# A change to a kernel

A Trainium2 kernel in raw Bass. Each change is traced through the code before it is run; then its result is given, and at the end why.

## The kernel

This version passes the check below.

~~~python
import concourse.bass as bass
from concourse import mybir
from contextlib import ExitStack
BATCH = 2048
P = 128
NUM_TABLES = 26
F = NUM_TABLES + 1
FM = F - 1
PAIRS = F * FM // 2
LOOKED_UP = (4, 5, 6, 10, 23, 24)
GATHERED = tuple(f for f in range(NUM_TABLES) if f not in LOOKED_UP)
ORDER = (0,) + tuple(1 + f for f in GATHERED + LOOKED_UP)
X = len(LOOKED_UP)
NG = len(GATHERED)
ROWS = 1000
KT = 8
KP = ROWS // KT
B = 32
TILES = 4
GROUPS = BATCH // (P * TILES)
ALL_TILES = GROUPS * TILES
GS = P * TILES
QUADS = P // 4
DUO_SAMPLES = 2 * P
CHUNKS = ((0, 1, 2), (3, 4, 5))
HALF = 2
TB = 4
NB = -(-NG // TB)
BATCH_SIZES = tuple(min(TB, NG - b * TB) for b in range(NB))
QB = 4
GB = QUADS // QB
ZC = [(c, min(P, PAIRS - c)) for c in range(0, PAIRS, P)]
PAIR_AT = [sum(FM - k for k in range(i)) for i in range(F)]
H1, H2 = 512, 256
H1C, H2C = H1 // P, H2 // P
USE_DENSE = H1C
USE_L2 = USE_DENSE + 1
USE_L3 = USE_L2 + H2C
USES = USE_L3 + 1
assert USES % 2 == 0 and NB % 2 == 1 and sum(len(c) for c in CHUNKS) == X
def counts(value):
    return not isinstance(value, int) or value > 0
def dlrm_kernel(nc, dense, ids_tiles, ids_rows, gathered_tables, looked_up_tables, w1, b1, w2, b2, w3,
                identity_c, row_numbers_c, out):
    f32 = mybir.dt.float32
    f32r = mybir.dt.float32r
    i32 = mybir.dt.int32
    ALU = mybir.AluOpType
    RELU = mybir.ActivationFunctionType.Relu
    ctx = ExitStack()
    with ctx:
        def sb(name, shape, dt=f32):
            return ctx.enter_context(nc.sbuf_tensor(name, shape, dt))
        def bank(name):
            return ctx.enter_context(nc.psum_tensor(name, [P, 512], f32))
        def sem(name):
            return ctx.enter_context(nc.semaphore(name))
        identity = sb("identity", [P, P])
        row_numbers = sb("row_numbers", [KP, KT])
        indices = sb("indices", [P, TILES, NUM_TABLES], i32)
        ids = [sb(f"ids{h}", [P, HALF, DUO_SAMPLES], i32) for h in range(2)]
        rows = sb("rows", [P, 2, NG, P])
        dense_rows = sb("dense_rows", [P, 2, P])
        table_hi = sb("table_hi", [KP, X, KT * P], f32r)
        table_lo = sb("table_lo", [KP, X, KT * P], f32r)
        onehot = sb("onehot", [KP, 2, KT, DUO_SAMPLES], f32r)
        rows_t = sb("rows_t", [P, TILES, QUADS, 4, B])
        dots = sb("dots", [P, QUADS, FM])
        turned = sb("turned", [P, FM, B])
        pairs = sb("pairs", [P, PAIRS])
        pairs_t = sb("pairs_t", [P, len(ZC), GS])
        dense_t = sb("dense_t", [P, GS])
        h1_t = sb("h1_t", [P, H1C, GS])
        h2_t = sb("h2_t", [P, H2C, GS])
        w1_sb = sb("w1_sb", [P, 1 + len(ZC), H1])
        w2_sb = sb("w2_sb", [P, H1C, H2])
        w3_sb = sb("w3_sb", [P, H2C])
        b1_sb = sb("b1_sb", [P, H1C])
        b2_sb = sb("b2_sb", [P, H2C])
        y_sb = sb("y_sb", [P, ALL_TILES])
        w1_dense2 = pairs_t[:, 2, :]
        staged = [h1_t[0:KP, 0:2, :].rearrange("p c n -> p (c n)"),
                  h1_t[0:KP, 2:4, :].rearrange("p c n -> p (c n)"),
                  pairs_t[0:KP, 0:2, :].rearrange("p c n -> p (c n)")]
        STAGED = len(staged)
        transpose_banks = [bank(f"transpose_bank{i}") for i in range(2)]
        lookup_banks = [bank(f"lookup_bank{i}") for i in range(2)]
        dots_banks = [bank(f"dots_bank{i}") for i in range(2)]
        layer_banks = [bank(f"layer_bank{i}") for i in range(2)]
        identity_loaded = sem("identity_loaded")
        numbers_loaded = sem("numbers_loaded")
        weights_loaded = sem("weights_loaded")
        table_staged = [sem(f"table_staged{s}") for s in range(STAGED)]
        hi_made = sem("hi_made")
        lo_made = sem("lo_made")
        memory_cleared = sem("memory_cleared")
        dense_weights_summed = sem("dense_weights_summed")
        indices_loaded = [sem(f"indices_loaded{t}") for t in range(TILES)]
        ids_loaded = [sem(f"ids_loaded{h}") for h in range(2)]
        dense_loaded = sem("dense_loaded")
        gathers_begun = sem("gathers_begun")
        gathered = [[sem(f"gathered{s}_{b}") for b in range(NB)] for s in range(2)]
        onehot_made = sem("onehot_made")
        looked_up = sem("looked_up")
        lookup_stored = sem("lookup_stored")
        transposed = sem("transposed")
        transposed_stored = sem("transposed_stored")
        dense_stored = sem("dense_stored")
        dots_done = sem("dots_done")
        dots_stored_act = sem("dots_stored_act")
        dots_stored_dve = sem("dots_stored_dve")
        dots_turned = sem("dots_turned")
        pairs_packed = sem("pairs_packed")
        pairs_transposed = sem("pairs_transposed")
        pairs_t_stored = sem("pairs_t_stored")
        layer_done = sem("layer_done")
        layer_stored = sem("layer_stored")
        out_stored = sem("out_stored")
        def looked_up_before(g, t, k=0):
            return (g * 2 + t // 2) * X + (len(CHUNKS[0]) if t % 2 else 0) + k
        def lookup_slot(t, k):
            return looked_up_before(0, t, k) % 2
        def uses_before(g, t):
            return 2 + (g * 2 + t // 2) * USES
        SHIFTS = (-1, -2, USES - 2, USES - 3)
        def after(g, t):
            return (g, t + 1) if t + 1 < TILES else (g + 1, 0)
        BESIDE = ((2, 3), (4,), (), ())
        LAST = (GROUPS - 1, TILES - 1)
        block = ctx.enter_context(nc.Block())
        @block.sync
        def _(sp):
            def load_indices(g, t):
                tile = g * TILES + t
                if counts(tile - 3):
                    sp.wait_ge(transposed, (tile - 3) * NB)
                sp.dma_start(indices[:, t, :], ids_tiles[bass.ds(tile, 1), :, :].rearrange("a p f -> p (a f)")
                             ).then_inc(indices_loaded[t], 16)
            def load_dense(g, t):
                duo = g * 2 + t // 2
                if counts(duo):
                    sp.wait_ge(dense_stored, duo)
                sp.dma_start(dense_rows[:],
                             dense[bass.ds(duo * DUO_SAMPLES, DUO_SAMPLES), :].rearrange("(t p) d -> p t d", p=P)
                             ).then_inc(dense_loaded, 16)
            def load_ids(g, t, h):
                tables = CHUNKS[t % 2][h * HALF:(h + 1) * HALF]
                before = looked_up_before(g, t)
                made = before if h else before - len(CHUNKS[(t + 1) % 2]) + HALF
                if counts(made):
                    sp.wait_ge(onehot_made, made)
                sp.dma_start(ids[h][:, 0:len(tables), :],
                             ids_rows[tables[0]:tables[-1] + 1,
                                      bass.ds(g * GS + (t // 2) * DUO_SAMPLES, DUO_SAMPLES)]
                             .partition_broadcast(P)).then_inc(ids_loaded[h], 16)
            def load_tile(g, t):
                load_indices(g, t)
                load_ids(g, t, 0)
                load_ids(g, t, 1)
            def stage_table(x):
                s = x % STAGED
                if x >= STAGED:
                    sp.wait_ge(lo_made, x - STAGED + 1)
                full = KP // 16 * 16
                src = looked_up_tables[x].rearrange("(p k) d -> p (k d)", k=KT)
                sp.dma_start(staged[s][0:full, :], src[0:full, :]).then_inc(table_staged[s], 16)
                sp.dma_start(staged[s][full:KP, :], src[full:KP, :]).then_inc(table_staged[s], 16)
            load_indices(0, 0)
            stage_table(0)
            load_ids(0, 0, 0)
            sp.dma_start(row_numbers[:], row_numbers_c).then_inc(numbers_loaded, 16)
            stage_table(1)
            sp.dma_start(identity[:], identity_c).then_inc(identity_loaded, 16)
            load_dense(0, 0)
            stage_table(2)
            load_ids(0, 0, 1)
            stage_table(3)
            stage_table(4)
            load_indices(0, 1)
            stage_table(5)
            load_ids(0, 1, 0)
            sp.dma_start(w1_sb[:, 0, :], w1[0:P, :]).then_inc(weights_loaded, 16)
            sp.dma_start(w1_dense2, w1[P:2 * P, :]).then_inc(weights_loaded, 16)
            for c, (at, n) in enumerate(ZC):
                sp.dma_start(w1_sb[0:n, 1 + c, :], w1[2 * P + at:2 * P + at + n, :]).then_inc(weights_loaded, 16)
            sp.dma_start(w2_sb[:], w2.rearrange("(c p) n -> p c n", p=P)).then_inc(weights_loaded, 16)
            sp.dma_start(w3_sb[:], w3).then_inc(weights_loaded, 16)
            sp.dma_start(b1_sb[:], b1).then_inc(weights_loaded, 16)
            sp.dma_start(b2_sb[:], b2).then_inc(weights_loaded, 16)
            load_indices(0, 2)
            load_ids(0, 1, 1)
            load_ids(0, 2, 0)
            load_ids(0, 2, 1)
            load_dense(0, 2)
            load_tile(0, 3)
            with sp.Fori(1, GROUPS) as g:
                for t in range(TILES):
                    load_tile(g, t)
                    if t % 2 == 0:
                        load_dense(g, t)
        WEIGHT_LOADS = 2 + len(ZC) + 4
        @block.gpsimd
        def _(pool):
            def gather_tile(g, t):
                tile = g * TILES + t
                pool.wait_ge(indices_loaded[t], (g + 1) * 16)
                if counts(tile - 1):
                    pool.wait_ge(transposed, (tile - 1) * NB)
                pool.sem_inc(gathers_begun, 1)
                for n, f in enumerate(GATHERED):
                    nc.gpsimd.indirect_dma_start(
                        rows[:, t % 2, n, :], None, gathered_tables[n],
                        bass.IndirectOffsetOnAxis(indices[:, t, f:f + 1], 0)
                    ).then_inc(gathered[t % 2][n // TB], 16)
            for t in range(TILES):
                gather_tile(0, t)
            with pool.Fori(1, GROUPS) as g:
                for t in range(TILES):
                    gather_tile(g, t)
        @block.tensor
        def _(pe):
            def transpose_pairs(g, t, stored, bank=0):
                tile = g * TILES + t
                pe.wait_ge(pairs_packed, tile + 1)
                pe.wait_ge(transposed_stored, stored)
                for c, (at, n) in enumerate(ZC):
                    last = nc.tensor.transpose(transpose_banks[bank][0:n, c * P:(c + 1) * P],
                                               pairs[:, at:at + n], identity[:])
                last.then_inc(pairs_transposed, 1)
            def transpose_features(g, t, b):
                tile = g * TILES + t
                if b == 0:
                    if counts(tile):
                        pe.wait_ge(transposed_stored, tile * NB)
                elif b == 1:
                    if counts(tile - 1):
                        pe.wait_ge(pairs_t_stored, tile - 1)
                else:
                    pe.wait_ge(transposed_stored, tile * NB + b - 1)
                pe.wait_ge(gathered[t % 2][b], (g * 2 + t // 2 + 1) * 16 * BATCH_SIZES[b])
                into = transpose_banks[(b + 1) % 2]
                for i in range(BATCH_SIZES[b]):
                    last = nc.tensor.transpose(into[:, i * P:(i + 1) * P], rows[:, t % 2, b * TB + i, :],
                                               identity[:])
                last.then_inc(transposed, 1)
            def transpose_dense(duo, bank):
                pe.wait_ge(dense_loaded, (duo + 1) * 16)
                for t in range(2):
                    last = nc.tensor.transpose(layer_banks[bank][:, t * P:(t + 1) * P], dense_rows[:, t, :],
                                               identity[:])
                last.then_inc(layer_done, 1)
            def look_up(g, t, k):
                x = CHUNKS[t % 2][k]
                before = looked_up_before(g, t, k)
                pe.wait_ge(onehot_made, before + 1)
                if counts(before - 1):
                    pe.wait_ge(lookup_stored, before - 1)
                s = lookup_slot(t, k)
                if isinstance(before, int) and before < X:
                    pe.wait_ge(lo_made, x + 1)
                for n in range(KT):
                    for half in (table_hi, table_lo):
                        last = nc.tensor.matmul(lookup_banks[s][:, 0:DUO_SAMPLES],
                                                half[:, x, n * P:(n + 1) * P], onehot[:, s, n, :],
                                                start=(n == 0 and half is table_hi),
                                                stop=(n == KT - 1 and half is table_lo))
                last.then_inc(looked_up, 1)
            def dot_products(g, t):
                tile = g * TILES + t
                pe.wait_ge(transposed_stored, (tile + 1) * NB)
                pe.wait_ge(dense_stored, g * 2 + t // 2 + 1)
                pe.wait_ge(lookup_stored, (g * 2 + t // 2 + 1) * X)
                for i in range(GB):
                    if counts(tile * GB + i - 1):
                        pe.wait_ge(dots_stored_act, tile * GB + i - 1)
                        pe.wait_ge(dots_stored_dve, tile * GB + i - 1)
                    for b in range(QB):
                        quad = rows_t[:, t, i * QB + b, :, :]
                        last = nc.tensor.matmul(dots_banks[i % 2][0:3 * B + FM, b * 4 * FM:(b + 1) * 4 * FM],
                                                quad.rearrange("p j f -> p (j f)")[:, 1:1 + 3 * B + FM],
                                                quad[:, :, 0:FM], start=True, stop=True)
                    last.then_inc(dots_done, 1)
            def step(g, t, layer_3_of=None):
                transpose_features(g, t, 0)
                transpose_features(g, t, 1)
                for k in range(len(CHUNKS[(t + 1) % 2])):
                    look_up(*after(g, t), k)
                    for b in BESIDE[k]:
                        transpose_features(g, t, b)
                    if k == 0 and layer_3_of is not None:
                        layer_3(*layer_3_of)
            def layer_1(g, t, outputs, n=DUO_SAMPLES, shift=0):
                before = uses_before(g, t)
                at = t * P
                for m in outputs:
                    pe.wait_ge(layer_stored, before + shift + m - 1)
                    into = layer_banks[(shift + m) % 2][:, 0:n]
                    nc.tensor.matmul(into, w1_sb[:, 0, m * P:(m + 1) * P], dense_t[:, at:at + n],
                                     start=True, stop=False)
                    for c, (_, k) in enumerate(ZC):
                        last = nc.tensor.matmul(into, w1_sb[0:k, 1 + c, m * P:(m + 1) * P],
                                                pairs_t[0:k, c, at:at + n], start=False,
                                                stop=(c == len(ZC) - 1))
                    last.then_inc(layer_done, 1)
            def layer_2(g, t, n=DUO_SAMPLES, shift=0):
                pe.wait_ge(layer_stored, uses_before(g, t) + shift + USE_L2)
                at = t * P
                for m in range(H2C):
                    into = layer_banks[(shift + USE_L2 + m) % 2][:, 0:n]
                    for c in range(H1C):
                        last = nc.tensor.matmul(into, w2_sb[:, c, m * P:(m + 1) * P], h1_t[:, c, at:at + n],
                                                start=(c == 0), stop=(c == H1C - 1))
                    last.then_inc(layer_done, 1)
            def layer_3(g, t, n=DUO_SAMPLES, shift=0):
                pe.wait_ge(layer_stored, uses_before(g, t) + shift + USE_L3)
                at = t * P
                into = layer_banks[(shift + USE_L3) % 2]
                for a in range(n // P):
                    for c in range(H2C):
                        last = nc.tensor.matmul(into[:, a:a + 1], h2_t[:, c, at + a * P:at + (a + 1) * P],
                                                w3_sb[:, c:c + 1], start=(c == 0), stop=(c == H2C - 1))
                last.then_inc(layer_done, 1)
            def finish_layer_1(g, t):
                layer_1(g, t, (H1C - 1,))
                pe.wait_ge(layer_stored, uses_before(g, t) + USE_DENSE - 1)
                transpose_dense(g * 2 + t // 2 + 2, USE_DENSE % 2)
            for k in range(len(CHUNKS[0])):
                look_up(0, 0, k)
            pe.wait_ge(identity_loaded, 16)
            transpose_dense(0, 0)
            step(0, 0)
            pe.wait_ge(memory_cleared, 2)
            dot_products(0, 0)
            step(0, 1)
            transpose_pairs(0, 0, 2 * NB - 1)
            dot_products(0, 1)
            transpose_dense(1, 1)
            step(0, 2)
            pe.wait_ge(weights_loaded, WEIGHT_LOADS * 16)
            pe.wait_ge(dense_weights_summed, 1)
            with pe.Fori(0, GROUPS - 1) as g:
                T = g * TILES
                transpose_pairs(g, 1, (T + 3) * NB - 1)
                dot_products(g, 2)
                pe.wait_ge(pairs_t_stored, T + 2)
                layer_1(g, 0, range(H1C - 1))
                step(g, 3)
                finish_layer_1(g, 0)
                transpose_pairs(g, 2, (T + 4) * NB - 1)
                dot_products(g, 3)
                layer_2(g, 0)
                step(g + 1, 0, layer_3_of=(g, 0))
                transpose_pairs(g, 3, (T + 5) * NB - 1)
                dot_products(g + 1, 0)
                pe.wait_ge(pairs_t_stored, T + 4)
                layer_1(g, 2, range(H1C - 1))
                step(g + 1, 1)
                finish_layer_1(g, 2)
                transpose_pairs(g + 1, 0, (T + 6) * NB - 1)
                dot_products(g + 1, 1)
                layer_2(g, 2)
                step(g + 1, 2, layer_3_of=(g, 2))
            g, t = LAST
            batches_before = (ALL_TILES - 1) * NB
            transpose_pairs(g, 1, batches_before - 1)
            dot_products(g, 2)
            transpose_features(g, t, 0)
            transpose_features(g, t, 1)
            pe.wait_ge(pairs_t_stored, ALL_TILES - 2)
            layer_1(g, 0, range(H1C))
            transpose_features(g, t, 2)
            layer_2(g, 0, shift=SHIFTS[0])
            transpose_features(g, t, 3)
            layer_3(g, 0, shift=SHIFTS[0])
            transpose_pairs(g, 2, batches_before + NB - 2, bank=1)
            pe.wait_ge(pairs_t_stored, ALL_TILES - 1)
            transpose_features(g, t, NB - 1)
            dot_products(g, t)
            layer_1(g, 2, range(H1C), n=P, shift=SHIFTS[0])
            layer_2(g, 2, n=P, shift=SHIFTS[1])
            layer_3(g, 2, n=P, shift=SHIFTS[1])
            transpose_pairs(g, t, ALL_TILES * NB)
            pe.wait_ge(pairs_t_stored, ALL_TILES)
            layer_1(g, t, range(H1C), n=P, shift=SHIFTS[2])
            layer_2(g, t, n=P, shift=SHIFTS[3])
            layer_3(g, t, n=P, shift=SHIFTS[3])
        ACT_BLOCKS = ((0, 1, 2), (0, 1))
        DVE_BLOCKS = ((3,), (2, 3))
        def dots_block(i, j):
            return dots_banks[i % 2][B * j:B * j + FM, 0:QB * 4 * FM].rearrange(
                "p (b j f) -> p b j f", j=4, f=FM)[:, :, j, :]
        @block.scalar
        def _(act):
            def store_look_up(g, t, k):
                s = lookup_slot(t, k)
                act.wait_ge(looked_up, looked_up_before(g, t, k) + 1)
                pair = rows_t[:, t - t % 2:t - t % 2 + 2, :, :, 1 + NG + CHUNKS[t % 2][k]]
                nc.scalar.copy(pair.rearrange("p a q j -> p a j q"),
                               lookup_banks[s][:, 0:DUO_SAMPLES].rearrange("p (a j q) -> p a j q", a=2, j=4)
                               ).then_inc(lookup_stored, 1)
            def store_features(g, t, b):
                into = transpose_banks[(b + 1) % 2]
                act.wait_ge(transposed, (g * TILES + t) * NB + b + 1)
                at, n = 1 + b * TB, BATCH_SIZES[b]
                nc.scalar.copy(rows_t[:, t, :, :, at:at + n].rearrange("p q j f -> p f j q"),
                               into[:, 0:n * P].rearrange("p (f j q) -> p f j q", f=n, j=4)
                               ).then_inc(transposed_stored, 1)
            def store_dense(t, use, bank):
                act.wait_ge(layer_done, use + 1)
                src = layer_banks[bank][:, 0:DUO_SAMPLES]
                nc.scalar.copy(rows_t[:, t:t + 2, :, :, 0].rearrange("p t q j -> p t j q"),
                               src.rearrange("p (t j q) -> p t j q", t=2, j=4)).then_inc(dense_stored, 1)
                nc.scalar.copy(dense_t[:, t * P:t * P + DUO_SAMPLES], src).then_inc(layer_stored, 1)
            def step(g, t, layer_3_of=None):
                store_features(g, t, 0)
                store_features(g, t, 1)
                for k in range(len(CHUNKS[(t + 1) % 2])):
                    store_look_up(*after(g, t), k)
                    for b in BESIDE[k]:
                        store_features(g, t, b)
                    if k == 0 and layer_3_of is not None:
                        store_layer_3(*layer_3_of)
            def store_dots(g, t):
                tile = g * TILES + t
                if counts(tile):
                    act.wait_ge(dots_turned, tile)
                for i in range(GB):
                    act.wait_ge(dots_done, tile * GB + i + 1)
                    for j in ACT_BLOCKS[i % 2]:
                        last = nc.scalar.copy(dots[B * j:B * j + FM, i * QB:(i + 1) * QB, :], dots_block(i, j))
                    last.then_inc(dots_stored_act, 1)
            def store_layer_1(g, t, outputs, n=DUO_SAMPLES, shift=0):
                before = uses_before(g, t)
                at = t * P
                for m in outputs:
                    act.wait_ge(layer_done, before + shift + m + 1)
                    nc.scalar.activation(h1_t[:, m, at:at + n], layer_banks[(shift + m) % 2][:, 0:n], RELU,
                                         bias=b1_sb[:, m:m + 1]).then_inc(layer_stored, 1)
            def store_layer_2(g, t, n=DUO_SAMPLES, shift=0):
                before = uses_before(g, t)
                at = t * P
                for m in range(H2C):
                    act.wait_ge(layer_done, before + shift + USE_L2 + m + 1)
                    nc.scalar.activation(h2_t[:, m, at:at + n], layer_banks[(shift + USE_L2 + m) % 2][:, 0:n],
                                         RELU, bias=b2_sb[:, m:m + 1]).then_inc(layer_stored, 1)
            def store_layer_3(g, t, n=DUO_SAMPLES, shift=0):
                act.wait_ge(layer_done, uses_before(g, t) + shift + USE_L3 + 1)
                tiles = n // P
                nc.scalar.copy(y_sb[:, bass.ds(g * TILES + t, tiles)],
                               layer_banks[(shift + USE_L3) % 2][:, 0:tiles]).then_inc(layer_stored, 1)
            def finish_layer_1(g, t):
                store_layer_1(g, t, (H1C - 1,))
                store_dense(t, uses_before(g, t) + USE_DENSE, USE_DENSE % 2)
            for x in range(X):
                act.wait_ge(table_staged[x % STAGED], (x // STAGED + 1) * 32)
                nc.scalar.copy(table_hi[:, x, :], staged[x % STAGED]).then_inc(hi_made, 1)
                if x >= 3:
                    store_look_up(0, 0, x - 3)
            store_dense(0, use=0, bank=0)
            step(0, 0)
            act.wait_ge(memory_cleared, 2)
            store_dots(0, 0)
            step(0, 1)
            store_dots(0, 1)
            store_dense(2, use=1, bank=1)
            step(0, 2)
            act.wait_ge(weights_loaded, WEIGHT_LOADS * 16)
            with act.Fori(0, GROUPS - 1) as g:
                store_dots(g, 2)
                store_layer_1(g, 0, range(H1C - 1))
                step(g, 3)
                finish_layer_1(g, 0)
                store_dots(g, 3)
                store_layer_2(g, 0)
                step(g + 1, 0, layer_3_of=(g, 0))
                store_dots(g + 1, 0)
                store_layer_1(g, 2, range(H1C - 1))
                step(g + 1, 1)
                finish_layer_1(g, 2)
                store_dots(g + 1, 1)
                store_layer_2(g, 2)
                step(g + 1, 2, layer_3_of=(g, 2))
            g, t = LAST
            store_dots(g, 2)
            store_features(g, t, 0)
            store_features(g, t, 1)
            store_layer_1(g, 0, range(H1C))
            store_features(g, t, 2)
            store_layer_2(g, 0, shift=SHIFTS[0])
            store_features(g, t, 3)
            store_layer_3(g, 0, shift=SHIFTS[0])
            store_features(g, t, NB - 1)
            store_dots(g, t)
            store_layer_1(g, 2, range(H1C), n=P, shift=SHIFTS[0])
            store_layer_2(g, 2, n=P, shift=SHIFTS[1])
            store_layer_3(g, 2, n=P, shift=SHIFTS[1])
            store_layer_1(g, t, range(H1C), n=P, shift=SHIFTS[2])
            store_layer_2(g, t, n=P, shift=SHIFTS[3])
            store_layer_3(g, t, n=P, shift=SHIFTS[3])
            act.wait_ge(layer_stored, uses_before(g, t) + SHIFTS[3] + USE_L3 + 1)
            act.dma_start(out, y_sb[:]).then_inc(out_stored, 16)
            act.wait_ge(out_stored, 16)
        @block.vector
        def _(dve):
            def start_onehot(g, t, k):
                h = k // HALF
                before = looked_up_before(g, t, k)
                dve.wait_ge(ids_loaded[h], (g * TILES + t + 1) * 16)
                if counts(before - 1):
                    dve.wait_ge(looked_up, before - 1)
            def make_onehot(t, k, n):
                return nc.vector.tensor_scalar(onehot[:, lookup_slot(t, k), n, :],
                                               ids[k // HALF][0:KP, k % HALF, :],
                                               row_numbers[:, n:n + 1], None, ALU.is_equal)
            def whole_onehot(g, t, k):
                start_onehot(g, t, k)
                for n in range(KT):
                    last = make_onehot(t, k, n)
                last.then_inc(onehot_made, 1)
            def store_dots(g, t, i):
                tile = g * TILES + t
                dve.wait_ge(dots_done, tile * GB + i + 1)
                for j in DVE_BLOCKS[i % 2]:
                    last = nc.vector.tensor_copy(dots[B * j:B * j + FM, i * QB:(i + 1) * QB, :], dots_block(i, j))
                last.then_inc(dots_stored_dve, 1)
            def turn_dots(g, t):
                tile = g * TILES + t
                dve.wait_ge(dots_stored_act, (tile + 1) * GB)
                dve.wait_ge(dots_stored_dve, (tile + 1) * GB)
                nc.vector.transpose(turned[:, :, :], dots[:, :, :].rearrange("p q i -> p i q")
                                    ).then_inc(dots_turned, 1)
            def pack_pairs(g, t, features):
                tile = g * TILES + t
                if features[0] == 0:
                    dve.wait_ge(dots_turned, tile + 1)
                    if counts(tile):
                        dve.wait_ge(pairs_transposed, tile)
                for i in features:
                    last = nc.vector.tensor_copy(pairs[:, PAIR_AT[i]:PAIR_AT[i + 1]], turned[:, i, i:FM])
                if features[-1] == FM - 1:
                    last.then_inc(pairs_packed, 1)
            def store_pairs_t(g, t, bank=0):
                tile = g * TILES + t
                dve.wait_ge(pairs_transposed, tile + 1)
                for c in range(0, len(ZC), 2):
                    n = ZC[c][1]
                    cs = min(2, len(ZC) - c)
                    last = nc.vector.tensor_copy(
                        pairs_t[0:n, c:c + cs, t * P:(t + 1) * P],
                        transpose_banks[bank][0:n, c * P:(c + cs) * P].rearrange("p (c s) -> p c s", c=cs))
                last.then_inc(pairs_t_stored, 1)
            def step(g, t, dots_of, look_ups=True):
                ahead = after(g, t)
                parts = iter([(k, n) for k in range(2) for n in range(KT)] if look_ups else ())
                def some_onehots(count):
                    for _, (k, n) in zip(range(count), parts):
                        if n == 0:
                            start_onehot(*ahead, k)
                        last = make_onehot(ahead[1], k, n)
                        if n == KT - 1:
                            last.then_inc(onehot_made, 1)
                some_onehots(4)
                for i in range(GB):
                    store_dots(*dots_of, i)
                    some_onehots(2 - i % 2)
                turn_dots(*dots_of)
                pack_pairs(*dots_of, range(FM // 2))
                if look_ups:
                    for k in range(2, len(CHUNKS[(t + 1) % 2])):
                        whole_onehot(*ahead, k)
                pack_pairs(*dots_of, range(FM // 2, FM))
            nc.vector.memset(dots[:], 0.0).then_inc(memory_cleared, 1)
            nc.vector.memset(rows_t[:, :, :, :, F:B], 0.0).then_inc(memory_cleared, 1)
            dve.wait_ge(numbers_loaded, 16)
            def make_lo(x):
                dve.wait_ge(table_staged[x % STAGED], (x // STAGED + 1) * 32)
                dve.wait_ge(hi_made, x + 1)
                nc.vector.tensor_tensor(table_lo[:, x, :], staged[x % STAGED], table_hi[:, x, :].bitcast(f32),
                                        ALU.subtract).then_inc(lo_made, 1)
            for t, chunk in enumerate(CHUNKS):
                for k, x in enumerate(chunk):
                    make_lo(x)
                    whole_onehot(0, t, k)
            dve.wait_ge(weights_loaded, WEIGHT_LOADS * 16)
            nc.vector.tensor_tensor(w1_sb[:, 0, :], w1_sb[:, 0, :], w1_dense2, ALU.add
                                    ).then_inc(dense_weights_summed, 1)
            step(0, 1, (0, 0))
            store_pairs_t(0, 0)
            step(0, 2, (0, 1))
            with dve.Fori(0, GROUPS - 1) as g:
                store_pairs_t(g, 1)
                step(g, 3, (g, 2))
                store_pairs_t(g, 2)
                step(g + 1, 0, (g, 3))
                store_pairs_t(g, 3)
                step(g + 1, 1, (g + 1, 0))
                store_pairs_t(g + 1, 0)
                step(g + 1, 2, (g + 1, 1))
            g, t = LAST
            store_pairs_t(g, 1)
            step(g, t, (g, 2), look_ups=False)
            store_pairs_t(g, 2, bank=1)
            for i in range(GB):
                store_dots(g, t, i)
            turn_dots(g, t)
            pack_pairs(g, t, range(FM))
            store_pairs_t(g, t)
def kernel(**inputs):
    import numpy as np
    import concourse.bacc as bacc
    from concourse.bass_utils import run_bass_kernel_spmd
    def pair_row(i, j):
        a, b = sorted((ORDER[i], ORDER[j]))
        return P + a * (F - 1) - a * (a - 1) // 2 + b - a - 1
    w1_rows = list(range(P)) + list(range(P + PAIRS, P + PAIRS + P))
    w1_rows += [pair_row(i, j) for i in range(F) for j in range(i + 1, F)]
    ids = np.asarray(inputs["ids"])
    arrays = {
        "dense": np.asarray(inputs["r_dense_features"]),
        "ids_tiles": ids.reshape(BATCH // P, P, NUM_TABLES),
        "ids_rows": ids.T[list(LOOKED_UP)],
        "w1": np.asarray(inputs["W_top1"])[w1_rows],
        "b1": np.asarray(inputs["b_top1"]).reshape(H1C, P).T,
        "w2": np.asarray(inputs["W_top2"]),
        "b2": np.asarray(inputs["b_top2"]).reshape(H2C, P).T,
        "w3": np.asarray(inputs["W_top3"]).reshape(H2C, P).T,
        "identity": np.eye(P, dtype=np.float32),
        "row_numbers": np.arange(ROWS, dtype=np.float32).reshape(KP, KT),
    }
    for f in range(NUM_TABLES):
        arrays[f"tbl_{f}"] = np.asarray(inputs[f"tbl_{f}"])
    arrays = {f"in_{k}": np.ascontiguousarray(a) for k, a in arrays.items()}
    nc = bacc.Bacc("TRN2", target_bir_lowering=False, num_devices=1)
    ap = {k[3:]: nc.dram_tensor(k, a.shape, mybir.dt.from_np(a.dtype), kind="ExternalInput").ap()
          for k, a in arrays.items()}
    out = nc.dram_tensor("out", [P, ALL_TILES], mybir.dt.float32, kind="ExternalOutput").ap()
    dlrm_kernel(nc, ap["dense"], ap["ids_tiles"], ap["ids_rows"], [ap[f"tbl_{f}"] for f in GATHERED],
                [ap[f"tbl_{f}"] for f in LOOKED_UP], ap["w1"], ap["b1"], ap["w2"], ap["b2"], ap["w3"],
                ap["identity"], ap["row_numbers"], out)
    result = run_bass_kernel_spmd(nc, [arrays], core_ids=[0])
    return result.results[0]["out"].T.reshape(BATCH, 1)
~~~

## The check

Each version is built for the chip and then run in the instruction-level simulator with its race detector on. The run must end, and the outputs must be finite and agree with the reference within bounds. A version can fail by a data race, a semaphore race, a deadlock, NaN or inf, wrong values, a read of memory that it has not written, or a refusal by the build. The simulator fills memory that was never written with NaN and refuses most reads of bytes that still belong to an earlier tile.

## Change 1, to the kernel above

~~~diff
--- before.py
+++ after.py
@@ -7,7 +7,7 @@
 F = NUM_TABLES + 1
 FM = F - 1
 PAIRS = F * FM // 2
-LOOKED_UP = (4, 5, 6, 10, 23, 24)
+LOOKED_UP = (2, 4, 5, 6, 10, 23, 24)
 GATHERED = tuple(f for f in range(NUM_TABLES) if f not in LOOKED_UP)
 ORDER = (0,) + tuple(1 + f for f in GATHERED + LOOKED_UP)
 X = len(LOOKED_UP)
@@ -22,7 +22,7 @@
 GS = P * TILES
 QUADS = P // 4
 DUO_SAMPLES = 2 * P
-CHUNKS = ((0, 1, 2), (3, 4, 5))
+CHUNKS = ((0, 1, 2, 3), (4, 5, 6))
 HALF = 2
 TB = 4
 NB = -(-NG // TB)
@@ -122,7 +122,7 @@
             return looked_up_before(0, t, k) % 2
         def uses_before(g, t):
             return 2 + (g * 2 + t // 2) * USES
-        SHIFTS = (-1, -2, USES - 2, USES - 3)
+        SHIFTS = (-1, USES - 2)
         def after(g, t):
             return (g, t + 1) if t + 1 < TILES else (g + 1, 0)
         BESIDE = ((2, 3), (4,), (), ())
@@ -177,7 +177,8 @@
             stage_table(3)
             stage_table(4)
             load_indices(0, 1)
-            stage_table(5)
+            for x in range(5, X):
+                stage_table(x)
             load_ids(0, 1, 0)
             sp.dma_start(w1_sb[:, 0, :], w1[0:P, :]).then_inc(weights_loaded, 16)
             sp.dma_start(w1_dense2, w1[P:2 * P, :]).then_inc(weights_loaded, 16)
@@ -227,7 +228,7 @@
                     last = nc.tensor.transpose(transpose_banks[bank][0:n, c * P:(c + 1) * P],
                                                pairs[:, at:at + n], identity[:])
                 last.then_inc(pairs_transposed, 1)
-            def transpose_features(g, t, b):
+            def transpose_features(g, t, b, bank=None):
                 tile = g * TILES + t
                 if b == 0:
                     if counts(tile):
@@ -236,9 +237,9 @@
                     if counts(tile - 1):
                         pe.wait_ge(pairs_t_stored, tile - 1)
                 else:
-                    pe.wait_ge(transposed_stored, tile * NB + b - 1)
+                    pe.wait_ge(transposed_stored, tile * NB + b - (bank is None))
                 pe.wait_ge(gathered[t % 2][b], (g * 2 + t // 2 + 1) * 16 * BATCH_SIZES[b])
-                into = transpose_banks[(b + 1) % 2]
+                into = transpose_banks[(b + 1) % 2 if bank is None else bank]
                 for i in range(BATCH_SIZES[b]):
                     last = nc.tensor.transpose(into[:, i * P:(i + 1) * P], rows[:, t % 2, b * TB + i, :],
                                                identity[:])
@@ -280,15 +281,13 @@
                                                 quad.rearrange("p j f -> p (j f)")[:, 1:1 + 3 * B + FM],
                                                 quad[:, :, 0:FM], start=True, stop=True)
                     last.then_inc(dots_done, 1)
-            def step(g, t, layer_3_of=None):
+            def step(g, t):
                 transpose_features(g, t, 0)
                 transpose_features(g, t, 1)
                 for k in range(len(CHUNKS[(t + 1) % 2])):
                     look_up(*after(g, t), k)
                     for b in BESIDE[k]:
                         transpose_features(g, t, b)
-                    if k == 0 and layer_3_of is not None:
-                        layer_3(*layer_3_of)
             def layer_1(g, t, outputs, n=DUO_SAMPLES, shift=0):
                 before = uses_before(g, t)
                 at = t * P
@@ -302,26 +301,28 @@
                                                 pairs_t[0:k, c, at:at + n], start=False,
                                                 stop=(c == len(ZC) - 1))
                     last.then_inc(layer_done, 1)
-            def layer_2(g, t, n=DUO_SAMPLES, shift=0):
-                pe.wait_ge(layer_stored, uses_before(g, t) + shift + USE_L2)
+            def layer_2(g, t, n=DUO_SAMPLES, shift=0, dense=True):
+                before, first = uses_before(g, t), shift + USE_L2 - (not dense)
                 at = t * P
+                pe.wait_ge(layer_stored, before + shift + H1C)
                 for m in range(H2C):
-                    into = layer_banks[(shift + USE_L2 + m) % 2][:, 0:n]
+                    pe.wait_ge(layer_stored, before + first + m - 1)
+                    into = layer_banks[(first + m) % 2][:, 0:n]
                     for c in range(H1C):
                         last = nc.tensor.matmul(into, w2_sb[:, c, m * P:(m + 1) * P], h1_t[:, c, at:at + n],
                                                 start=(c == 0), stop=(c == H1C - 1))
                     last.then_inc(layer_done, 1)
-            def layer_3(g, t, n=DUO_SAMPLES, shift=0):
-                pe.wait_ge(layer_stored, uses_before(g, t) + shift + USE_L3)
+            def layer_3(g, t, n=DUO_SAMPLES, shift=0, dense=True):
+                use = shift + USE_L3 - (not dense)
+                pe.wait_ge(layer_stored, uses_before(g, t) + use)
                 at = t * P
-                into = layer_banks[(shift + USE_L3) % 2]
                 for a in range(n // P):
                     for c in range(H2C):
-                        last = nc.tensor.matmul(into[:, a:a + 1], h2_t[:, c, at + a * P:at + (a + 1) * P],
+                        last = nc.tensor.matmul(layer_banks[use % 2][:, a:a + 1],
+                                                h2_t[:, c, at + a * P:at + (a + 1) * P],
                                                 w3_sb[:, c:c + 1], start=(c == 0), stop=(c == H2C - 1))
                 last.then_inc(layer_done, 1)
-            def finish_layer_1(g, t):
-                layer_1(g, t, (H1C - 1,))
+            def next_dense(g, t):
                 pe.wait_ge(layer_stored, uses_before(g, t) + USE_DENSE - 1)
                 transpose_dense(g * 2 + t // 2 + 2, USE_DENSE % 2)
             for k in range(len(CHUNKS[0])):
@@ -345,21 +346,25 @@
                 pe.wait_ge(pairs_t_stored, T + 2)
                 layer_1(g, 0, range(H1C - 1))
                 step(g, 3)
-                finish_layer_1(g, 0)
+                layer_1(g, 0, (H1C - 1,))
                 transpose_pairs(g, 2, (T + 4) * NB - 1)
                 dot_products(g, 3)
+                next_dense(g, 0)
                 layer_2(g, 0)
-                step(g + 1, 0, layer_3_of=(g, 0))
+                step(g + 1, 0)
+                layer_3(g, 0)
                 transpose_pairs(g, 3, (T + 5) * NB - 1)
                 dot_products(g + 1, 0)
                 pe.wait_ge(pairs_t_stored, T + 4)
                 layer_1(g, 2, range(H1C - 1))
                 step(g + 1, 1)
-                finish_layer_1(g, 2)
+                layer_1(g, 2, (H1C - 1,))
                 transpose_pairs(g + 1, 0, (T + 6) * NB - 1)
                 dot_products(g + 1, 1)
+                next_dense(g, 2)
                 layer_2(g, 2)
-                step(g + 1, 2, layer_3_of=(g, 2))
+                step(g + 1, 2)
+                layer_3(g, 2)
             g, t = LAST
             batches_before = (ALL_TILES - 1) * NB
             transpose_pairs(g, 1, batches_before - 1)
@@ -369,21 +374,22 @@
             pe.wait_ge(pairs_t_stored, ALL_TILES - 2)
             layer_1(g, 0, range(H1C))
             transpose_features(g, t, 2)
-            layer_2(g, 0, shift=SHIFTS[0])
+            layer_2(g, 0, dense=False)
             transpose_features(g, t, 3)
-            layer_3(g, 0, shift=SHIFTS[0])
+            layer_3(g, 0, dense=False)
             transpose_pairs(g, 2, batches_before + NB - 2, bank=1)
+            transpose_features(g, t, NB - 1, bank=0)
             pe.wait_ge(pairs_t_stored, ALL_TILES - 1)
-            transpose_features(g, t, NB - 1)
+            layer_1(g, 2, (0, 1), n=P, shift=SHIFTS[0])
             dot_products(g, t)
-            layer_1(g, 2, range(H1C), n=P, shift=SHIFTS[0])
-            layer_2(g, 2, n=P, shift=SHIFTS[1])
-            layer_3(g, 2, n=P, shift=SHIFTS[1])
-            transpose_pairs(g, t, ALL_TILES * NB)
+            layer_1(g, 2, (2, 3), n=P, shift=SHIFTS[0])
+            layer_2(g, 2, n=P, shift=SHIFTS[0], dense=False)
+            layer_3(g, 2, n=P, shift=SHIFTS[0], dense=False)
+            transpose_pairs(g, t, ALL_TILES * NB, bank=1)
             pe.wait_ge(pairs_t_stored, ALL_TILES)
-            layer_1(g, t, range(H1C), n=P, shift=SHIFTS[2])
-            layer_2(g, t, n=P, shift=SHIFTS[3])
-            layer_3(g, t, n=P, shift=SHIFTS[3])
+            layer_1(g, t, range(H1C), n=P, shift=SHIFTS[1])
+            layer_2(g, t, n=P, shift=SHIFTS[1], dense=False)
+            layer_3(g, t, n=P, shift=SHIFTS[1], dense=False)
         ACT_BLOCKS = ((0, 1, 2), (0, 1))
         DVE_BLOCKS = ((3,), (2, 3))
         def dots_block(i, j):
@@ -398,8 +404,8 @@
                 nc.scalar.copy(pair.rearrange("p a q j -> p a j q"),
                                lookup_banks[s][:, 0:DUO_SAMPLES].rearrange("p (a j q) -> p a j q", a=2, j=4)
                                ).then_inc(lookup_stored, 1)
-            def store_features(g, t, b):
-                into = transpose_banks[(b + 1) % 2]
+            def store_features(g, t, b, bank=None):
+                into = transpose_banks[(b + 1) % 2 if bank is None else bank]
                 act.wait_ge(transposed, (g * TILES + t) * NB + b + 1)
                 at, n = 1 + b * TB, BATCH_SIZES[b]
                 nc.scalar.copy(rows_t[:, t, :, :, at:at + n].rearrange("p q j f -> p f j q"),
@@ -411,15 +417,13 @@
                 nc.scalar.copy(rows_t[:, t:t + 2, :, :, 0].rearrange("p t q j -> p t j q"),
                                src.rearrange("p (t j q) -> p t j q", t=2, j=4)).then_inc(dense_stored, 1)
                 nc.scalar.copy(dense_t[:, t * P:t * P + DUO_SAMPLES], src).then_inc(layer_stored, 1)
-            def step(g, t, layer_3_of=None):
+            def step(g, t):
                 store_features(g, t, 0)
                 store_features(g, t, 1)
                 for k in range(len(CHUNKS[(t + 1) % 2])):
                     store_look_up(*after(g, t), k)
                     for b in BESIDE[k]:
                         store_features(g, t, b)
-                    if k == 0 and layer_3_of is not None:
-                        store_layer_3(*layer_3_of)
             def store_dots(g, t):
                 tile = g * TILES + t
                 if counts(tile):
@@ -436,20 +440,19 @@
                     act.wait_ge(layer_done, before + shift + m + 1)
                     nc.scalar.activation(h1_t[:, m, at:at + n], layer_banks[(shift + m) % 2][:, 0:n], RELU,
                                          bias=b1_sb[:, m:m + 1]).then_inc(layer_stored, 1)
-            def store_layer_2(g, t, n=DUO_SAMPLES, shift=0):
-                before = uses_before(g, t)
+            def store_layer_2(g, t, n=DUO_SAMPLES, shift=0, dense=True):
+                before, first = uses_before(g, t), shift + USE_L2 - (not dense)
                 at = t * P
                 for m in range(H2C):
-                    act.wait_ge(layer_done, before + shift + USE_L2 + m + 1)
-                    nc.scalar.activation(h2_t[:, m, at:at + n], layer_banks[(shift + USE_L2 + m) % 2][:, 0:n],
+                    act.wait_ge(layer_done, before + first + m + 1)
+                    nc.scalar.activation(h2_t[:, m, at:at + n], layer_banks[(first + m) % 2][:, 0:n],
                                          RELU, bias=b2_sb[:, m:m + 1]).then_inc(layer_stored, 1)
-            def store_layer_3(g, t, n=DUO_SAMPLES, shift=0):
-                act.wait_ge(layer_done, uses_before(g, t) + shift + USE_L3 + 1)
-                tiles = n // P
-                nc.scalar.copy(y_sb[:, bass.ds(g * TILES + t, tiles)],
-                               layer_banks[(shift + USE_L3) % 2][:, 0:tiles]).then_inc(layer_stored, 1)
-            def finish_layer_1(g, t):
-                store_layer_1(g, t, (H1C - 1,))
+            def store_layer_3(g, t, n=DUO_SAMPLES, shift=0, dense=True):
+                use, tiles = shift + USE_L3 - (not dense), n // P
+                act.wait_ge(layer_done, uses_before(g, t) + use + 1)
+                nc.scalar.copy(y_sb[:, bass.ds(g * TILES + t, tiles)], layer_banks[use % 2][:, 0:tiles]
+                               ).then_inc(layer_stored, 1)
+            def store_next_dense(g, t):
                 store_dense(t, uses_before(g, t) + USE_DENSE, USE_DENSE % 2)
             for x in range(X):
                 act.wait_ge(table_staged[x % STAGED], (x // STAGED + 1) * 32)
@@ -469,35 +472,40 @@
                 store_dots(g, 2)
                 store_layer_1(g, 0, range(H1C - 1))
                 step(g, 3)
-                finish_layer_1(g, 0)
+                store_layer_1(g, 0, (H1C - 1,))
                 store_dots(g, 3)
+                store_next_dense(g, 0)
                 store_layer_2(g, 0)
-                step(g + 1, 0, layer_3_of=(g, 0))
+                step(g + 1, 0)
+                store_layer_3(g, 0)
                 store_dots(g + 1, 0)
                 store_layer_1(g, 2, range(H1C - 1))
                 step(g + 1, 1)
-                finish_layer_1(g, 2)
+                store_layer_1(g, 2, (H1C - 1,))
                 store_dots(g + 1, 1)
+                store_next_dense(g, 2)
                 store_layer_2(g, 2)
-                step(g + 1, 2, layer_3_of=(g, 2))
+                step(g + 1, 2)
+                store_layer_3(g, 2)
             g, t = LAST
             store_dots(g, 2)
             store_features(g, t, 0)
             store_features(g, t, 1)
             store_layer_1(g, 0, range(H1C))
             store_features(g, t, 2)
-            store_layer_2(g, 0, shift=SHIFTS[0])
+            store_layer_2(g, 0, dense=False)
             store_features(g, t, 3)
-            store_layer_3(g, 0, shift=SHIFTS[0])
-            store_features(g, t, NB - 1)
+            store_layer_3(g, 0, dense=False)
+            store_features(g, t, NB - 1, bank=0)
+            store_layer_1(g, 2, (0, 1), n=P, shift=SHIFTS[0])
             store_dots(g, t)
-            store_layer_1(g, 2, range(H1C), n=P, shift=SHIFTS[0])
-            store_layer_2(g, 2, n=P, shift=SHIFTS[1])
-            store_layer_3(g, 2, n=P, shift=SHIFTS[1])
-            store_layer_1(g, t, range(H1C), n=P, shift=SHIFTS[2])
-            store_layer_2(g, t, n=P, shift=SHIFTS[3])
-            store_layer_3(g, t, n=P, shift=SHIFTS[3])
-            act.wait_ge(layer_stored, uses_before(g, t) + SHIFTS[3] + USE_L3 + 1)
+            store_layer_1(g, 2, (2, 3), n=P, shift=SHIFTS[0])
+            store_layer_2(g, 2, n=P, shift=SHIFTS[0], dense=False)
+            store_layer_3(g, 2, n=P, shift=SHIFTS[0], dense=False)
+            store_layer_1(g, t, range(H1C), n=P, shift=SHIFTS[1])
+            store_layer_2(g, t, n=P, shift=SHIFTS[1], dense=False)
+            store_layer_3(g, t, n=P, shift=SHIFTS[1], dense=False)
+            act.wait_ge(layer_stored, uses_before(g, t) + SHIFTS[1] + USE_L3)
             act.dma_start(out, y_sb[:]).then_inc(out_stored, 16)
             act.wait_ge(out_stored, 16)
         @block.vector
@@ -604,7 +612,7 @@
                 store_dots(g, t, i)
             turn_dots(g, t)
             pack_pairs(g, t, range(FM))
-            store_pairs_t(g, t)
+            store_pairs_t(g, t, bank=1)
 def kernel(**inputs):
     import numpy as np
     import concourse.bacc as bacc
~~~

### Trace

1. Hunks in diff order.
- `LOOKED_UP` gains table 2: X=7, NG=19, new `ORDER`. This touches `rows`, `table_hi`, `table_lo`, the `rows_t` columns and the gather counts.
- `CHUNKS` = 4+3: the `ids` halves, the `onehot` slots and the lookup banks.
- `SHIFTS` = (-1, 6).
- SP stages tables 5 and 6 before `load_ids(0, 1, 0)`.
- `transpose_features` and `store_features` get a `bank` argument.
- `step` loses layer 3. `layer_2` and `layer_3` get `dense` and new waits. `finish_layer_1` splits, and the dense transpose moves after the dot products.
- The PE and ACT tails are reordered. The final wait and the last `store_pairs_t` bank change.

2. Shapes and space. BATCH_SIZES is 4,4,4,4,3 and NB stays 5, so the assert holds (USES=8, 4+3=7). Bytes per partition: identity and row numbers 544, indices 416, ids 4096, rows 19456, dense_rows 1024, the tables 57344, onehot 16384, rows_t 65536, dots and turned 6656, pairs 1404, pairs_t 6144, dense_t 2048, h1_t 8192, h2_t 4096, w1 8192, w2 4096, small ones 96. The sum is 205724, against about 212992 usable. It fits.

3. Does an odd X break the slots? `lookup_slot` uses `looked_up_before(0, t, k) % 2`. The group term is g*14, which is even, and t//2 is kept in the call. So t=2, k=0 gives 7, slot 1, and (0,1,2) is number 6, slot 0. Alternation holds for every g.

4. ids. Chunk 0 has h=1 tables (2,3), filling `ids[1][:, 0:2]`, and k=3 reads `ids[1][0:KP, 1, :]`. Chunk 1 has h=0 rows 4:6 and h=1 row 6:7. WAR: `load_ids(0,1,0)` waits made = 4-4+2 = 2 and `load_ids(0,1,1)` waits 4. `load_ids(0,2,0)` waits 7-3+2 = 6, and `load_ids(1,0,0)` waits 14-3+2 = 13. Each is exactly the last reader of the half being overwritten.

5. Does the startup with seven tables deadlock?
- SP `stage_table(6)` waits lo_made 4, and only then issues `load_ids(0,1,0)`.
- DVE runs lo0, onehot0, lo1, onehot1, lo2, onehot2 (looked_up 1), then lo3. lo3 needs `table_staged[0]` at 64, given by stage 3 after lo_made 1, and hi_made 4.
- ACT makes hi3 before `store_look_up(0,0,0)`, so lo3 is reached. Stage 6 is released without needing ids of tile 1.
- DVE onehot3 waits looked_up 2. PE reaches that, as its first two lookups need no lookup_stored.
- ACT at x=3..6 stores k=0..3, which matches the four PE lookups of `range(len(CHUNKS[0]))`.
- lo6 waits `table_staged[0]` at 96 and hi_made 7. ACT hi6 follows store k=2, which needs looked_up 3, and PE has that from onehot2.
- onehot (0,1,2) waits looked_up 5. That comes from the first lookup of PE `step(0,0)`, `look_up(0,1,0)`, which does not need it.
No cycle.

6. Is staging slot 0, aliased on `h1_t`, overwritten early? ACT first writes `h1_t` after a `layer_done` from `layer_1`. PE got there past `dense_weights_summed`, which DVE raises after waiting for and issuing everything in its table loop. PE also waited lo_made 7 in `look_up(0,1,2)`. Closed.

7. Four onehots per step. DVE interleaves 4+12 = 16 instructions, covering k=0,1, then makes k=2,3 whole. k=3 waits until lookup k=1 of the same chunk is done. PE gets k=1 after features 2 and 3, which depend on gathers and ACT, not on the second half of `pack_pairs`. `BESIDE` has four entries. `dot_products` waits lookup_stored multiples of 7: (0,0) needs 7, and `step(0,0)` supplies numbers 4..6. The last table's column is 1+19+6 = 26, just below F=27, where the memset begins.

8. Gathers. The last batch raises its semaphore 3*16 per tile, and the wait uses `16 * BATCH_SIZES[b]`. For (3,3): 8*48 = 384. Agrees.

9. Loop layer order. The uses on PE are 0..2, 3, dense 4, L2 5 and 6, L3 7. ACT stores in the same order. `next_dense` waits before+3, which frees bank 0 of use 2. `layer_2` m=0 now waits only before+4: bank 1, whose previous use 3 is stored by that count, and all of h1 is stored too. m=1 waits before+5, when the dense copy has left bank 0. `layer_3` waits before+7: both h2 halves are stored and bank 1 is free of use 5. The next `layer_1` m=0 waits before+7 (bank 0, use 6) and m=1 waits before+8, the layer 3 store. ACT does that store before `store_dots(g+1, 0)`.

10. Does the late dense transpose starve anything? `dot_products(g+1,0)` needs dense_stored 2g+3, given by `store_next_dense(g,0)` before `step(g+1,0)`. SP `load_dense(1,0)` needs dense_stored 2, given before the loop. `load_dense(1,2)` needs 3, and its load is first used after `dot_products(1,1)`. The indices and ids ahead of it need onehot_made 21, made in DVE `step(1,0)`, which does not wait for dense duo 3. `dense_t[:, 0:256]` is rewritten after `layer_1(g,0)` ends, since TensorE matmuls complete in program order.

11. Tail, duo (3,0), before=50, shift 0. L1 takes uses 50..53. L2 first=4: waits 54, 53 and 54, banks 0 and 1, uses 54 and 55. L3 use 6: wait 56, bank 0. Use 54 in bank 0 follows use 52, stored at 53. Correct.

12. Tail transpose banks. `transpose_pairs(3,2)` in bank 1 waits transposed_stored 78, so batch 2 is out of bank 1. Batch 4 goes to bank 0 with wait 75+4 = 79, so batch 3 is stored. Here `b - (bank is None)` is 4, stricter than the default. ACT reads `bank=0` for it. Could ACT's read of bank 0 meet DVE? DVE reads bank 1. The last pairs transpose uses bank 1 after pairs_t_stored 15 and after transposed_stored 80. DVE passes `bank=1` too. Closed.

13. Tail, tile (3,2), before=58, shift -1. L1 m=0 waits 56, bank 1, use 57 (previous use 55). m=1 waits 57, bank 0. ACT stores those two before `store_dots(g, t)`, matching PE. m=2,3 take uses 59, 60. L2 first=3: wait 61, then 60 and 61, banks 1 and 0. L3 use 5: wait 63, bank 1. pairs_t_stored 15 precedes these reads.

14. Tile (3,3), shift 6: next use 64. L1 m=0 waits 63, bank 0. L2 first=10: waits 68, 67 and 68, uses 68, 69. L3 use 12: wait 70, bank 0. The final ACT wait is 58+6+7 = 71, equal to uses 0..70. `y_sb` columns are 12-13, 14, 15.

15. Values. `pair_row` sorts through `ORDER`, so the w1 rows follow the new feature order. Whether table 2 has exactly 1000 rows, which the `KP` staging requires, is set by inputs that are not printed. `ROWS` is a single constant, and nothing printed contradicts it.

16. Weighing. No fault was found in counts, banks or space. The riskiest access is batch 4 in transpose bank 0 beside the pairs in bank 1. The wait `tile * NB + b - (bank is None)` = 79 closes it. The remaining doubt is the size of table 2. The forecast is a pass.

Verdict before the run: it passes the check (chance of passing: 88 in 100).

### Result

The version passed the check.

## Why change 1 passed

A near version deadlocked:

~~~text
DeadlockException: Deadlock detected!
simulate(): machine quiescent with 17 timeline(s) still parked — deadlock:
  core 0 I-2398: parked on SemWait { wait: SyncWait { sync_type: semaphore, id: 103, ant_name: Some("table_staged0"), wait_mode: sem_ge_imm, wait_value: Some(96), wait_reg: None }, receive_overhead_ns: 8 }
  core 0 I-3154: parked on SemWait { wait: SyncWait { sync_type: semaphore, id: 103, ant_name: Some("table_staged0"), wait_mode: sem_ge_imm, wait_value: Some(96), wait_reg: None }, receive_overhead_ns: 11 }
[cut]
~~~

From that version to this one:

~~~diff
--- before.py
+++ after.py
@@ -178,5 +178,6 @@
             stage_table(4)
             load_indices(0, 1)
-            stage_table(5)
+            for x in range(5, X):
+                stage_table(x)
             load_ids(0, 1, 0)
             sp.dma_start(w1_sb[:, 0, :], w1[0:P, :]).then_inc(weights_loaded, 16)
~~~

The change could most easily have broken at startup. `X` becomes 7, and ACT's `for x in range(X)` follows it by itself; DVE's `make_lo(x)` follows `CHUNKS`, which the change extends to seven entries. For x=6 both wait on `table_staged[x % STAGED]`, slot 0, for `(x // STAGED + 1) * 32` = 96.

Each `stage_table` adds 32. Tables 0 and 3 bring slot 0 to 64, and only table 6 can bring it to 96. `for x in range(5, X):` issues that load.

The near version kept the literal `stage_table(5)`, so slot 0 stopped at 64. Its message shows two timelines parked on `table_staged0` at `wait_value: Some(96)`. I-2398 and I-3154 are likely the ACT copy's wait and `make_lo(6)`'s wait, since those are the only two waits in the code on that semaphore with that value. The message names no engine. In the kernel before the change, X was 6, the last table was 5, and slot 0 was never awaited above 64.

The added load closes no cycle. It waits `lo_made` 4, and reaching lo3 needs `looked_up` 1 through the third onehot, which needs only ids that SP has already queued.

The deciding rule comes from the code and is confirmed by the message: a wait's value must be reachable from the increments issued.

On a chip. No chip run of this version is shown, and a pass in the simulator leaves that open.

The trace in hindsight. The forecast was right. Step 5 decided it: it runs the seven-table startup and has "ACT hi6" and "lo6 waits `table_staged[0]` at 96", with SP's release at `lo_made` 4. That is exactly the load the near version lacked. Step 16 ranks a transpose bank as the riskiest access rather than this load, though step 5 had closed the load. Step 15 rested on an input shape that is not printed: "Whether table 2 has exactly 1000 rows". The pass settles that doubt for the test's inputs, since the staging and the values came through.

To carry over. When a change lengthens a list that drives consumer loops, check that every hand-unrolled producer call covers the new entries: compare each semaphore's highest awaited value with the sum of its issued increments, then check that the added producer's own wait is met before its consumers block.
